# A change to a kernel

A Trainium2 kernel in raw Bass. Each change is traced through the code before it is run; then its result is given, and at the end why.

## The inputs

From the reference program:

~~~python
kernel_name = 'mk_metaformer_d1_conv_nhwc512_r4_15d77f'
_drawn_inputs = setup_inputs
def setup_inputs(seed: int=0):
    np.random.seed(seed)
    _w = jnp.asarray
    def _rec_inputs():
        import jax
        import jax.numpy as jnp
        _gk = jax.random.key(seed)
        x = -0.000125 + 0.9999 * jax.random.normal(jax.random.fold_in(_gk, 1), (16, 16, 16, 128), jnp.float32)
        return x
    x = _rec_inputs()
    def _L0_conv_setup():
        import jax, jax.numpy as jnp
        import numpy as np
        GROUPS = 8
        STRIDES = (1, 1)
        DILATION = (1, 1)
        key = jax.random.key(seed)
        k1, k2, k3 = jax.random.split(key, 3)
        inputs = jax.random.normal(k1, (16, 16, 16, 128), dtype=jnp.float32)
        kernel = jax.random.normal(k2, (3, 3, 128 // GROUPS, 128), dtype=jnp.float32) * 0.05
        bias = jax.random.normal(k3, (128,), dtype=jnp.float32) * 0.05
        return {'inputs': inputs, 'kernel': kernel, 'bias': bias}
    _L0_conv_all = _L0_conv_setup()
    _L0_conv_in = {k: v for k, v in _L0_conv_all.items() if k in ('kernel', 'bias')}
    del _L0_conv_all
    def _L0_ffn_setup():
        import jax, jax.numpy as jnp
        import numpy as np
        B, S, D, H, E, K = (2, 512, 128, 256, 8, 2)
        def _moe(x, router_w, w_gate, w_up, w_down):
            bsz, seq, d = x.shape
            flat = x.reshape(-1, d)
            logits = flat @ router_w.T
            topk_vals, topk_idx = jax.lax.top_k(logits, K)
            topk_w = jax.nn.softmax(topk_vals, axis=-1)
            s = flat.shape[0]
            dense_w = jnp.zeros((s, E), dtype=flat.dtype).at[jnp.arange(s)[:, None], topk_idx].add(topk_w)
            g = jnp.einsum('sd,edh->esh', flat, w_gate)
            u = jnp.einsum('sd,edh->esh', flat, w_up)
            y = jnp.einsum('esh,ehd->esd', jax.nn.silu(g) * u, w_down)
            out = jnp.einsum('esd,se->sd', y, dense_w)
            return out.reshape(bsz, seq, d)
        key = jax.random.key(seed)
        k1, k2, k3, k4, k5 = jax.random.split(key, 5)
        return {'x': jax.random.normal(k1, (B, S, D), dtype=jnp.float32), 'router_w': jax.random.normal(k2, (E, D), dtype=jnp.float32) * D ** (-0.5), 'w_gate': jax.random.normal(k3, (E, D, H), dtype=jnp.float32) * D ** (-0.5), 'w_up': jax.random.normal(k4, (E, D, H), dtype=jnp.float32) * D ** (-0.5), 'w_down': jax.random.normal(k5, (E, H, D), dtype=jnp.float32) * H ** (-0.5)}
    _L0_ffn_all = _L0_ffn_setup()
    _L0_ffn_in = {k: v for k, v in _L0_ffn_all.items() if k in ('router_w', 'w_gate', 'w_up', 'w_down')}
    del _L0_ffn_all
    return {'x': x, 'L0_conv_kernel': _L0_conv_in['kernel'], 'L0_conv_bias': _L0_conv_in['bias'], 'L0_ffn_router_w': _L0_ffn_in['router_w'], 'L0_ffn_w_gate': _L0_ffn_in['w_gate'], 'L0_ffn_w_up': _L0_ffn_in['w_up'], 'L0_ffn_w_down': _L0_ffn_in['w_down']}
def setup_inputs(seed=0):
    import zlib
    import numpy as np
    out = dict(_drawn_inputs(seed))
    spreads = {}
    factors = {}
    for name, (base, spread) in spreads.items():
        noise = np.random.default_rng([zlib.crc32(name.encode()), seed]).standard_normal(out[name].shape)
        drawn = base * np.exp(spread * noise) if base else spread * noise
        out[name] = jnp.asarray(drawn.astype(out[name].dtype))
    for name, factor in factors.items():
        out[name] = (out[name] * factor).astype(out[name].dtype)
    return out
~~~

## The kernel

This version passes the check below. Lines that stand in the diff are not repeated here, as marked.

~~~python
from contextlib import ExitStack
import numpy as np
import concourse.bass as bass
from concourse import mybir
ALU = mybir.AluOpType
ACT = mybir.ActivationFunctionType
F32 = mybir.dt.float32
F32R = mybir.dt.float32r
# ... lines 9 to 27 stand in the diff
            return ctx.enter_context(nc.sbuf_tensor(name, shape, dt))
        def sem(name):
            return ctx.enter_context(nc.semaphore(name))
# ... lines 31 to 51 stand in the diff
        bn1, bn2 = sb("bn1", [P, TT, 6]), sb("bn2", [P, TT, 6])
        mv1, mv2 = sb("mv1", [P, TT, 2]), sb("mv2", [P, TT, 2])
        ve1, ve2 = sb("ve1", [P, TT]), sb("ve2", [P, TT])
        rstd1, rstd2 = sb("rstd1", [P, TT]), sb("rstd2", [P, TT])
        logits = sb("logits", [P, TT, E])
        top = sb("top", [P, TT, E])
        topi = sb("topi", [P, TT, E], U32)
        gap = sb("gap", [P, TT])
        th = sb("th", [P, TT])
        w12 = sb("w12", [P, 2, TT])
        hot = sb("hot", [P, 2, E, TT])
        dense = sb("dense", [P, P])
        denseT = sb("denseT", [E * TT, P])
        wb = [sb(f"wb{b}", [P, E, N]) for b in range(2)]
        sg = sb("sg", [P, 2, J, N])
        hh = sb("hh", [P, 2, J, N])
# ... lines 68 to 80 stand in the diff
        wb_loaded = [sem(f"wb_loaded{q}") for q in range(WBQ)]
        ident_zeroed, ident_ready, consts_ready, own_ready = (
            sem("ident_zeroed"), sem("ident_ready"), sem("consts_ready"), sem("own_ready"))
        ckc_hi_ready, ckc_lo_ready = sem("ckc_hi_ready"), sem("ckc_lo_ready")
        neghalf_ready, iota_ready = sem("neghalf_ready"), sem("iota_ready")
        ck_hi_ready, ck_lo_ready = sem("ck_hi_ready"), sem("ck_lo_ready")
        rw_hi_ready, rw_lo_ready = sem("rw_hi_ready"), sem("rw_lo_ready")
        ew_hi_ready, ew_lo_ready = sem("ew_hi_ready"), sem("ew_lo_ready")
# ... lines 89 to 95 stand in the diff
        denseT_ps_ready, denseT_ready = sem("denseT_ps_ready"), sem("denseT_ready")
        passed = sem("passed")
# ... lines 98 to 114 stand in the diff
            def routing(n, b):
                sp.wait_ge(denseT_ready, n + 1)
                sp.sem_inc(passed, 1)
                sp.dma_start(wb_dram[bass.ds(n, 1), :].rearrange("a (r p) -> (a r) p", p=P),
                             denseT[:]).then_inc(wb_out, 16)
                sp.wait_ge(wb_out, 16 * n + 16)
                sp.sem_inc(passed, 1)
                if not isinstance(n, int) or n >= 2:
                    sp.wait_ge(yw_ready, E * (n - 1))
                    sp.sem_inc(passed, 1)
                for q in range(WBQ):
                    lo, hi = q * E * N // WBQ, (q + 1) * E * N // WBQ
                    src = wb_dram[bass.ds(n, 1), lo:hi]
# ... lines 128 to 136 stand in the diff
                    store(c - 1, 1 - b)
                if load:
                    sp.wait_ge(t_ready, c + 1)
                    sp.sem_inc(passed, 1)
                    load_x(c + 2, b)
            chunk(0, 0, first=True)
            with sp.Fori(0, (chunks - 4) // 2) as i:
                chunk(2 * i + 1, 1)
                chunk(2 * i + 2, 0)
            chunk(chunks - 3, 1)
# ... lines 147 to 153 stand in the diff
                for t in range(TT):
                    last = nc.tensor.transpose(dst[:, t * P:(t + 1) * P], src(t), ident[:])
                last.then_inc(done, 1)
            def product(dst, w_hi, w_lo, v_hi, v_lo, start, stop):
                nc.tensor.matmul(dst, w_hi, v_lo, start=start, stop=False)
                nc.tensor.matmul(dst, w_hi, v_hi, start=False, stop=False)
                return nc.tensor.matmul(dst, w_lo, v_hi, start=False, stop=stop)
            def transpose_xn(n):
# ... lines 162 to 185 stand in the diff
            def route(n, b):
                pe.wait_ge(z_hi_ready, n + 1)
                pe.wait_ge(z_lo_ready, n + 1)
                for t in range(TT):
                    dst = ps_a[:, t * E:(t + 1) * E]
                    cols = slice(t * P, (t + 1) * P)
                    nc.tensor.matmul(dst, z_lo[b][:, cols], rw_hi[:], start=True, stop=False)
                    nc.tensor.matmul(dst, z_hi[b][:, cols], rw_lo[:], start=False, stop=False)
                    last = nc.tensor.matmul(dst, z_hi[b][:, cols], rw_hi[:], start=False, stop=True)
                last.then_inc(logits_ready, 1)
# ... lines 196 to 204 stand in the diff
                    pe.wait_ge(ew_lo_ready, e + 1)
                if not first or e >= 1:
                    pe.wait_ge(sg_ready, 2 * u - 1 + j)
                product(ps_g[j][:], ew_hi[:, e, j, :], ew_lo[:, e, j, :], z_hi[b][:], z_lo[b][:],
                        True, True).then_inc(g_ready, 1)
                if not first or e >= 1:
                    pe.wait_ge(h_ready, 2 * u - 1 + j)
                product(ps_u[j][:], ew_hi[:, e, J + j, :], ew_lo[:, e, J + j, :], z_hi[b][:], z_lo[b][:],
                        True, True).then_inc(u_ready, 1)
            def down(u, e, ub, first=False):
                if not first or e >= 2:
                    pe.wait_ge(yw_ready, u - 1)
                for j in range(J):
                    pe.wait_ge(h_hi_ready, 2 * u + j + 1)
                    pe.wait_ge(h_lo_ready, 2 * u + j + 1)
                    last = product(ps_y[ub][:], ew_hi[:, e, 2 * J + j, :], ew_lo[:, e, 2 * J + j, :],
                                   h_hi[:, ub, j, :], h_lo[:, ub, j, :], j == 0, j == J - 1)
                last.then_inc(y_ready, 1)
            def chunk(c, b, first=False, last=False):
                n = c + 1
                for e in range(E):
                    u = c * E + e
                    gate_up(u, e, 0, b, first)
# ... lines 228 to 234 stand in the diff
                        route(n, 1 - b)
                    gate_up(u, e, 1, b, first)
                    if not first or e >= 1:
                        down(u - 1, (e - 1) % E, (e - 1) % 2, first)
                    if e == 1 and not last:
# ... lines 240 to 247 stand in the diff
                    nc.tensor.matmul(ps_y[0][:, 0:P], ident[:], ident[:], start=True, stop=True)
            keep_warm(12)
            transpose_xn(0)
            keep_warm(4)
# ... lines 252 to 258 stand in the diff
            pe.wait_ge(rw_hi_ready, 1)
            pe.wait_ge(rw_lo_ready, 1)
            route(0, 0)
            chunk(0, 0, first=True)
            with pe.Fori(0, (chunks - 2) // 2) as i:
                chunk(2 * i + 1, 1)
# ... lines 265 to 282 stand in the diff
            def pair_weight(n):
                act.wait_ge(gap_ready, n + 1)
                nc.scalar.activation(th[:], gap[:], ACT.Tanh, scale=0.5).then_inc(th_ready, 1)
            def dense_rows(n):
                act.wait_ge(denseT_ps_ready, n + 1)
                if not isinstance(n, int) or n >= 1:
                    act.wait_ge(wb_out, 16 * n)
                nc.scalar.copy(denseT[:], ps_b[0:E * TT, 0:P]).then_inc(denseT_ready, 1)
            def chunk(c, b, first=False, last=False):
                n = c + 1
                for e in range(E):
                    u, ub = c * E + e, e % 2
                    if e == 3 and not last:
                        conv_relu(n)
                    for j in range(J):
                        act.wait_ge(g_ready, 2 * u + j + 1)
                        if not first or e >= 2:
                            act.wait_ge(h_ready, 2 * u - 3 + j)
                        nc.scalar.activation(sg[:, ub, j, :], ps_g[j][:], ACT.Silu).then_inc(sg_ready, 1)
                        if e == 0 and j == 0:
                            dense_rows(c)
                        if e == 2 and j == 0 and not last:
                            pad_heads(n)
                        if e == 5 and j == 0 and not last:
                            z_heads(n, 1 - b)
                    for j in range(J):
                        act.wait_ge(h_ready, 2 * u + j + 1)
                        if not first or e >= 2:
                            act.wait_ge(y_ready, u - 1)
                        nc.scalar.copy(h_hi[:, ub, j, :], hh[:, ub, j, :]).then_inc(h_hi_ready, 1)
# ... lines 313 to 319 stand in the diff
            act.wait_ge(ck_loaded, 16)
            nc.scalar.copy(ckc_hi[:], ck[:]).then_inc(ckc_hi_ready, 1)
            act.wait_ge(consts_ready, 3)
            pad_heads(0)
            act.wait_ge(rw_loaded, 16)
            nc.scalar.copy(rw_hi[:], rw[:]).then_inc(rw_hi_ready, 1)
            def weight_heads(e):
                act.wait_ge(ew_loaded[e], 16)
                nc.scalar.copy(ew_hi[:, e], ew[:, e]).then_inc(ew_hi_ready, 1)
            for e in (0, 1, 2, 3):
                weight_heads(e)
            act.wait_ge(bias_loaded, 16)
            conv_relu(0)
            weight_heads(4)
            weight_heads(5)
            z_heads(0, 0)
            weight_heads(6)
            pair_weight(0)
            weight_heads(7)
            chunk(0, 0, first=True)
            with act.Fori(0, (chunks - 2) // 2) as i:
                chunk(2 * i + 1, 1)
                chunk(2 * i + 2, 0)
            chunk(chunks - 1, 1, last=True)
        @block.vector
# ... lines 345 to 351 stand in the diff
                    last = nc.vector.bn_aggr(mv[:, t, :], bn[:, t, :])
# ... lines 353 to 385 stand in the diff
                                        ).then_inc(z_lo_ready, 1)
            def top_two(n):
                s = n * STEPS + 2 * TT
                dve.wait_ge(logits_ready, n + 1)
                nc.vector.tensor_copy(logits[:], ps_a[:, 0:TT * E].rearrange(tile4, t=TT)).then_inc(dve_step, 1)
                dve.wait_ge(dve_step, s + 1)
                dve.sem_inc(passed, 1)
                for t in range(TT):
                    nc.vector.max(top[:, t, :], logits[:, t, :]).then_inc(dve_step, 1)
                dve.wait_ge(dve_step, s + 1 + TT)
                nc.vector.tensor_tensor(gap[:], top[:, :, 0], top[:, :, 1], ALU.subtract).then_inc(gap_ready, 1)
                for t in range(TT):
                    last = nc.vector.max_index(topi[:, t, :], top[:, t, :], logits[:, t, :])
                last.then_inc(dve_step, 1)
                dve.wait_ge(dve_step, s + 2 + TT)
                for k in range(2):
                    last = nc.vector.tensor_tensor(
                        hot[:, k], topi[:, :, k:k + 1].rearrange("p t o -> p o t").broadcast_to([P, E, TT]),
                        iota8[:].rearrange("p (e o) -> p e o", o=1).broadcast_to([P, E, TT]), ALU.is_equal)
                last.then_inc(dve_step, 1)
            def dense_weights(n):
                s = n * STEPS + 3 * TT
                dve.wait_ge(th_ready, n + 1)
                nc.vector.tensor_scalar(w12[:, 0, :], th[:], 0.5, 0.5, ALU.mult, ALU.add)
                nc.vector.tensor_scalar(w12[:, 1, :], th[:], -0.5, 0.5, ALU.mult, ALU.add).then_inc(dve_step, 1)
                dve.wait_ge(dve_step, s + 4)
                for k in range(2):
                    last = nc.vector.tensor_tensor(hot[:, k], hot[:, k],
                                                   w12[:, k:k + 1, :].broadcast_to([P, E, TT]), ALU.mult)
                last.then_inc(dve_step, 1)
                dve.wait_ge(dve_step, s + 5)
                nc.vector.tensor_tensor(dense[:, 0:E * TT], hot[:, 0].rearrange("p e t -> p (e t)"),
                                        hot[:, 1].rearrange("p e t -> p (e t)"), ALU.add).then_inc(dense_ready, 1)
            def weigh(c, b, e, first=False):
                u, ub = c * E + e, e % 2
# ... lines 421 to 445 stand in the diff
                        nc.vector.tensor_tensor(hh[:, ub, j, :], ps_u[j][:], sg[:, ub, j, :], ALU.mult
                                                ).then_inc(h_ready, 1)
                        if e == 0 and j == 0 and not last:
                            stats_x(n, 1 - b)
# ... lines 450 to 456 stand in the diff
                        dense_weights(n)
                    for j in range(J):
                        dve.wait_ge(h_hi_ready, 2 * u + j + 1)
                        nc.vector.tensor_tensor(h_lo[:, ub, j, :], hh[:, ub, j, :],
                                                h_hi[:, ub, j, :].bitcast(F32), ALU.subtract).then_inc(h_lo_ready, 1)
# ... lines 462 to 468 stand in the diff
                        weigh(c, b, e - 1, first)
# ... lines 470 to 485 stand in the diff
            spread(ck_lo, ckc_lo[:], ck_lo_ready)
            dve.wait_ge(consts_ready, 3)
            pad_tails(0)
# ... lines 489 to 495 stand in the diff
            dense_weights(0)
            chunk(0, 0, first=True)
            with dve.Fori(0, (chunks - 2) // 2) as i:
                chunk(2 * i + 1, 1)
# ... lines 500 to 506 stand in the diff
            def inverse_std(mv, eps, ve, rstd, before, done):
                pool.sem_inc(passed, 1)
                nc.gpsimd.tensor_scalar(ve[:], mv[:, :, 1], 1.0, eps, ALU.mult, ALU.add).then_inc(pool_step, 1)
                pool.wait_ge(pool_step, before + 1)
                nc.gpsimd.tensor_tensor(rstd[:], ve[:], neghalf[:], ALU.pow).then_inc(done, 1)
            def rstd_x(n):
                pool.wait_ge(mv1_ready, n + 1)
                inverse_std(mv1, EPS_CONV, ve1, rstd1, n * STEPS, rstd1_ready)
            def rstd_t(n):
# ... lines 516 to 525 stand in the diff
                    if e == 0 and not last:
# ... lines 527 to 533 stand in the diff
            def weight_tails(e):
                pool.wait_ge(ew_hi_ready, e + 1)
                nc.gpsimd.tensor_tensor(ew_lo[:, e], ew[:, e], ew_hi[:, e].bitcast(F32), ALU.subtract
                                        ).then_inc(ew_lo_ready, 1)
            nc.gpsimd.memset(ident[:], 0.0).then_inc(ident_zeroed, 1)
            nc.gpsimd.memset(neghalf[:], -0.5).then_inc(neghalf_ready, 1)
# ... lines 540 to 552 stand in the diff
            nc.gpsimd.memset(pad_lo[:].bitcast(F32), 0.0).then_inc(consts_ready, 1)
            nc.gpsimd.memset(dense[:], 0.0).then_inc(consts_ready, 1)
            nc.gpsimd.iota(iota8[:], pattern=[[1, E]], base=0, channel_multiplier=0,
                           allow_small_or_imprecise_dtypes=True).then_inc(iota_ready, 1)
            for e in (0, 1, 2):
                weight_tails(e)
# ... lines 559 to 565 stand in the diff
                chunk(2 * i + 2, 0)
            chunk(chunks - 1, 1, last=True)
            accumulate(chunks - 1, 1, E - 1)
def kernel(x, L0_conv_kernel, L0_conv_bias, L0_ffn_router_w, L0_ffn_w_gate, L0_ffn_w_up, L0_ffn_w_down):
# ... lines 570 to 579 stand in the diff
            + [down.reshape(E, J, P, P).transpose(2, 0, 1, 3)], axis=2),
    }
    arrays = {k: np.ascontiguousarray(a) for k, a in arrays.items()}
# ... lines 583 to 588 stand in the diff
~~~

## The check

Each version is built for the chip and then run in the instruction-level simulator with its race detector on. The run must end, and the outputs must be finite and agree with the reference within bounds. A version can fail by a data race, a semaphore race, a deadlock, NaN or inf, wrong values, a read of memory that it has not written, or a refusal by the build. The simulator fills memory that was never written with NaN and refuses most reads of bytes that still belong to an earlier tile.

## Change 1, to the kernel above

~~~diff
--- before.py
+++ after.py
@@ -9,19 +9,21 @@
 U32 = mybir.dt.uint32
 P = 128
 IMG, HH, WW = 2, 16, 16
+PAIRS = HH // 2
 N = IMG * HH * WW
 TT = N // P
 E = 8
 J = 2
-TAPS = 9
 GROUPS = 8
 GC = P // GROUPS
+CH = 2
+HC = P // CH
+HG = GROUPS // CH
+BANDS = 2 * 3
 EPS_CONV, EPS_FFN = 1e-6, 1e-5
 WBQ = 4
-def metaformer_moe(nc, x, conv_k, conv_b, router_t, expert_w, out):
-    chunks = x.shape[0] // IMG
-    x_tok = x.rearrange("b h w c -> (b h w) c").rearrange("(n t p) c -> n p t c", t=TT, p=P)
-    out_tok = out.rearrange("b h w c -> (b h w) c").rearrange("(n t p) c -> n p t c", t=TT, p=P)
+def metaformer_moe(nc, x_rows, x_cols, conv_k, conv_b, router_t, expert_w, out_cols):
+    chunks = x_rows.shape[0]
     wb_dram = nc.dram_tensor("wb_dram", [chunks, E * N], F32, kind="Internal").ap()
     with ExitStack() as ctx:
         def sb(name, shape, dt=F32):
@@ -31,21 +33,23 @@
         ident = sb("ident", [P, P])
         iota8 = sb("iota8", [P, E])
         neghalf = sb("neghalf", [P, TT])
-        bias = sb("bias", [P, 1])
-        ck = sb("ck", [P, TAPS, GC])
-        ckc_hi, ckc_lo = sb("ckc_hi", [P, TAPS, GC], F32R), sb("ckc_lo", [P, TAPS, GC])
-        own = sb("own", [P, GROUPS, GC])
-        ck_hi, ck_lo = sb("ck_hi", [P, TAPS, P], F32R), sb("ck_lo", [P, TAPS, P], F32R)
+        bias = sb("bias", [P, CH])
+        ck = sb("ck", [P, CH * BANDS * 2, GC])
+        ckc_hi, ckc_lo = sb("ckc_hi", [P, CH * BANDS * 2, GC], F32R), sb("ckc_lo", [P, CH * BANDS * 2, GC])
+        own8 = sb("own8", [P, GROUPS, GC])
+        own = sb("own", [P, HG, GC])
+        ck_hi, ck_lo = sb("ck_hi", [P, CH * BANDS, P], F32R), sb("ck_lo", [P, CH * BANDS, P], F32R)
         rw = sb("rw", [P, E])
         rw_hi, rw_lo = sb("rw_hi", [P, E], F32R), sb("rw_lo", [P, E], F32R)
         ew = sb("ew", [P, E, 3 * J, P])
         ew_hi, ew_lo = sb("ew_hi", [P, E, 3 * J, P], F32R), sb("ew_lo", [P, E, 3 * J, P], F32R)
         xt = [sb(f"xt{b}", [P, TT, P]) for b in range(2)]
-        xn = sb("xn", [P, TT, P])
-        pad_hi = sb("pad_hi", [P, IMG, HH + 2, WW + 2], F32R)
-        pad_lo = sb("pad_lo", [P, IMG, HH + 2, WW + 2], F32R)
+        xc = [sb(f"xc{b}", [P, N]) for b in range(2)]
+        xn = sb("xn", [P, CH * IMG, P])
+        pad_hi = sb("pad_hi", [P, CH * IMG, PAIRS + 1, WW + 2], F32R)
+        pad_lo = sb("pad_lo", [P, CH * IMG, PAIRS + 1, WW + 2], F32R)
         relu = sb("relu", [P, N])
-        tt = [sb(f"tt{b}", [P, TT, P]) for b in range(2)]
+        tc = sb("tc", [P, N])
         zn = sb("zn", [P, TT, P])
         z_hi = [sb(f"z_hi{b}", [P, N], F32R) for b in range(2)]
         z_lo = [sb(f"z_lo{b}", [P, N], F32R) for b in range(2)]
@@ -68,13 +72,14 @@
         h_hi, h_lo = sb("h_hi", [P, 2, J, N], F32R), sb("h_lo", [P, 2, J, N], F32R)
         yw = sb("yw", [P, 2, N])
         acc = [sb(f"acc{b}", [P, N]) for b in range(2)]
-        res = sb("res", [P, TT, P])
         ps_g = [ctx.enter_context(nc.psum_tensor(f"ps_g{j}", [P, N], F32)) for j in range(J)]
         ps_u = [ctx.enter_context(nc.psum_tensor(f"ps_u{j}", [P, N], F32)) for j in range(J)]
         ps_y = [ctx.enter_context(nc.psum_tensor(f"ps_y{b}", [P, N], F32)) for b in range(2)]
         ps_a = ctx.enter_context(nc.psum_tensor("ps_a", [P, N], F32))
         ps_b = ctx.enter_context(nc.psum_tensor("ps_b", [P, N], F32))
+        conv_ps = [ps_b, ps_a]
         x_loaded = [sem(f"x_loaded{b}") for b in range(2)]
+        xc_loaded = [sem(f"xc_loaded{b}") for b in range(2)]
         ck_loaded, bias_loaded, rw_loaded = sem("ck_loaded"), sem("bias_loaded"), sem("rw_loaded")
         ew_loaded = [sem(f"ew_loaded{q}") for q in range(E)]
         wb_out, out_stored = sem("wb_out"), sem("out_stored")
@@ -89,7 +94,7 @@
         mv1_ready, xn_ready, xnT_ready = sem("mv1_ready"), sem("xn_ready"), sem("xnT_ready")
         rstd1_ready, rstd2_ready = sem("rstd1_ready"), sem("rstd2_ready")
         pad_hi_ready, pad_lo_ready, conv_ready = sem("pad_hi_ready"), sem("pad_lo_ready"), sem("conv_ready")
-        relu_ready, reluT_ready, t_ready = sem("relu_ready"), sem("reluT_ready"), sem("t_ready")
+        relu_ready, t_ready, t_rows_ready = sem("relu_ready"), sem("t_ready"), sem("t_rows_ready")
         mv2_ready, zn_ready, znT_ready = sem("mv2_ready"), sem("zn_ready"), sem("znT_ready")
         z_hi_ready, z_lo_ready, logits_ready = sem("z_hi_ready"), sem("z_lo_ready"), sem("logits_ready")
         gap_ready, th_ready, dense_ready = sem("gap_ready"), sem("th_ready"), sem("dense_ready")
@@ -98,17 +103,24 @@
         dve_step, pool_step = sem("dve_step"), sem("pool_step")
         g_ready, u_ready, sg_ready, h_ready = sem("g_ready"), sem("u_ready"), sem("sg_ready"), sem("h_ready")
         h_hi_ready, h_lo_ready, y_ready = sem("h_hi_ready"), sem("h_lo_ready"), sem("y_ready")
-        yw_ready, acc_ready, accT_ready, res_ready = sem("yw_ready"), sem("acc_ready"), sem("accT_ready"), sem("res_ready")
-        img = "p (b h w) -> p b h w"
+        yw_ready, acc_ready = sem("yw_ready"), sem("acc_ready")
+        parities = [(slice(0, HC), 0), (slice(HC, P), 1)]
+        banded = "p (q j w) -> p q j w"
         tile4 = "p (t c) -> p t c"
         block = ctx.enter_context(nc.Block())
         @block.sync
         def _(sp):
             def load_x(n, b):
-                sp.dma_start(xt[b][:], x_tok[bass.ds(n, 1)].rearrange("a p t c -> p (a t) c")
+                sp.dma_start(xt[b][:], x_rows[bass.ds(n, 1)].rearrange("a p t c -> p (a t) c")
                              ).then_inc(x_loaded[b], 16)
+                if not isinstance(n, int) or n >= 1:
+                    load_xc(n, b)
+            def load_xc(n, b):
+                sp.dma_start(xc[b][:], x_cols[bass.ds(n, 1)].rearrange("a p m -> (a p) m")).then_inc(xc_loaded[b], 16)
             load_x(0, 0)
             for e in range(E):
+                if e == 1:
+                    load_xc(0, 0)
                 if e == 2:
                     load_x(1, 1)
                 sp.dma_start(ew[:, e], expert_w[:, e]).then_inc(ew_loaded[e], 16)
@@ -128,9 +140,11 @@
                     sp.dma_start(wb[b][:, q * E // WBQ:(q + 1) * E // WBQ, :].rearrange("p e n -> p (e n)"),
                                  src.broadcast_to([P, hi - lo])).then_inc(wb_loaded[q], 16)
             def store(n, b):
-                sp.wait_ge(res_ready, n + 1)
+                sp.wait_ge(acc_ready, E * (n + 1))
                 sp.sem_inc(passed, 1)
-                sp.dma_start(out_tok[bass.ds(n, 1)].rearrange("a p t c -> p (a t) c"), res[:]).then_inc(out_stored, 16)
+                sp.wait_ge(out_stored, 16 * (n + 1))
+                sp.sem_inc(passed, 1)
+                sp.dma_start(out_cols[bass.ds(n, 1)].rearrange("a p m -> (a p) m"), acc[b][:]).then_inc(out_stored, 16)
             def chunk(c, b, first=False, last=False, load=True):
                 routing(c, b)
                 if not first:
@@ -147,7 +161,7 @@
             chunk(chunks - 2, 0, load=False)
             chunk(chunks - 1, 1, load=False)
             store(chunks - 1, 1)
-            sp.wait_ge(out_stored, 16 * chunks)
+            sp.wait_ge(out_stored, 16 * (chunks + 1))
         @block.tensor
         def _(pe):
             def transposes(dst, src, done):
@@ -162,24 +176,24 @@
                 pe.wait_ge(xn_ready, n + 1)
                 if not isinstance(n, int) or n >= 1:
                     pe.wait_ge(gap_ready, n)
-                transposes(ps_a, lambda t: xn[:, t, :], xnT_ready)
+                transposes(ps_a, lambda q: xn[:, q, :], xnT_ready)
             def conv(n):
                 pe.wait_ge(pad_hi_ready, n + 1)
                 pe.wait_ge(pad_lo_ready, n + 1)
                 if not isinstance(n, int) or n >= 1:
                     pe.wait_ge(denseT_ready, n)
-                dst = ps_b[:].rearrange(img, b=IMG, h=HH)
-                for k in range(TAPS):
-                    dy, dx = divmod(k, 3)
-                    v_hi = pad_hi[:, :, dy:dy + HH, dx:dx + WW]
-                    v_lo = pad_lo[:, :, dy:dy + HH, dx:dx + WW]
-                    last = product(dst, ck_hi[:, k, :], ck_lo[:, k, :], v_hi, v_lo, k == 0, k == TAPS - 1)
-                last.then_inc(conv_ready, 1)
-            def transpose_relu(n):
-                pe.wait_ge(relu_ready, n + 1)
-                if not isinstance(n, int) or n >= 2:
-                    pe.wait_ge(res_ready, n - 1)
-                transposes(ps_a, lambda t: relu[:, t * P:(t + 1) * P], reluT_ready)
+                for h in range(CH):
+                    dst = conv_ps[h][:, 0:N // CH].rearrange(banded, q=IMG, j=PAIRS)
+                    for k in range(BANDS):
+                        below, dx = divmod(k, 3)
+                        part = (slice(None), slice(h * IMG, (h + 1) * IMG), slice(below, below + PAIRS), slice(dx, dx + WW))
+                        w = h * BANDS + k
+                        last = product(dst, ck_hi[:, w, :], ck_lo[:, w, :], pad_hi[part], pad_lo[part],
+                                       k == 0, k == BANDS - 1)
+                    last.then_inc(conv_ready, 1)
+            def transpose_t(n):
+                pe.wait_ge(t_ready, n + 1)
+                transposes(ps_a, lambda t: tc[:, t * P:(t + 1) * P], t_rows_ready)
             def transpose_zn(n):
                 pe.wait_ge(zn_ready, n + 1)
                 transposes(ps_b, lambda t: zn[:, t, :], znT_ready)
@@ -196,9 +210,6 @@
             def transpose_dense(n):
                 pe.wait_ge(dense_ready, n + 1)
                 nc.tensor.transpose(ps_b[:, 0:P], dense[:], ident[:]).then_inc(denseT_ps_ready, 1)
-            def transpose_acc(n, b):
-                pe.wait_ge(acc_ready, (E - 1) * (n + 1))
-                transposes(ps_a, lambda t: acc[b][:, t * P:(t + 1) * P], accT_ready)
             def gate_up(u, e, j, b, first):
                 if first:
                     pe.wait_ge(ew_hi_ready, e + 1)
@@ -228,7 +239,7 @@
                     if e == 0:
                         transpose_dense(c)
                     if e == 3 and not last:
-                        transpose_relu(n)
+                        transpose_t(n)
                     if e == 5 and not last:
                         transpose_zn(n)
                     if e == 6 and not last:
@@ -240,8 +251,6 @@
                         transpose_xn(n)
                     if e == 2 and not last:
                         conv(n)
-                    if e == 2 and not first:
-                        transpose_acc(c - 1, 1 - b)
             pe.wait_ge(ident_ready, 1)
             def keep_warm(times):
                 for _ in range(times):
@@ -252,7 +261,7 @@
             pe.wait_ge(ck_hi_ready, 1)
             pe.wait_ge(ck_lo_ready, 1)
             conv(0)
-            transpose_relu(0)
+            transpose_t(0)
             keep_warm(16)
             transpose_zn(0)
             keep_warm(4)
@@ -265,18 +274,25 @@
                 chunk(2 * i + 2, 0)
             chunk(chunks - 1, 1, last=True)
             down(chunks * E - 1, E - 1, 1)
-            transpose_acc(chunks - 1, 1)
         @block.scalar
         def _(act):
             def pad_heads(n):
                 act.wait_ge(xnT_ready, n + 1)
-                nc.scalar.copy(pad_hi[:, :, 1:1 + HH, 1:1 + WW],
-                               ps_a[:].rearrange(img, b=IMG, h=HH)).then_inc(pad_hi_ready, 1)
+                for rows, par in parities:
+                    last = nc.scalar.copy(pad_hi[rows, :, par:par + PAIRS, 1:1 + WW],
+                                          ps_a[rows, :].rearrange(banded, q=CH * IMG, j=PAIRS))
+                last.then_inc(pad_hi_ready, 1)
             def conv_relu(n):
-                act.wait_ge(conv_ready, n + 1)
-                if not isinstance(n, int) or n >= 1:
-                    act.wait_ge(reluT_ready, n)
-                nc.scalar.activation(relu[:], ps_b[:], ACT.Relu, bias=bias[:, 0:1]).then_inc(relu_ready, 1)
+                if not isinstance(n, int) or n >= 1:
+                    act.wait_ge(t_ready, n)
+                for h in range(CH):
+                    act.wait_ge(conv_ready, CH * n + h + 1)
+                    for rows, par in parities:
+                        last = nc.scalar.activation(
+                            relu[h * HC:(h + 1) * HC, :].rearrange("p (b k m) -> p b k m", b=IMG, k=2)[:, :, par, :],
+                            conv_ps[h][rows, 0:N // CH].rearrange("p (b m) -> p b m", b=IMG),
+                            ACT.Relu, bias=bias[rows, h:h + 1])
+                last.then_inc(relu_ready, 1)
             def z_heads(n, b):
                 act.wait_ge(znT_ready, n + 1)
                 nc.scalar.copy(z_hi[b][:], ps_b[:]).then_inc(z_hi_ready, 1)
@@ -313,7 +329,7 @@
                     if e == 6 and not last:
                         pair_weight(n)
             act.dma_start(ck[:], conv_k).then_inc(ck_loaded, 16)
-            act.dma_start(bias[:], conv_b.rearrange("(c a) -> c a", a=1)).then_inc(bias_loaded, 16)
+            act.dma_start(bias[:], conv_b).then_inc(bias_loaded, 16)
             act.dma_start(rw[:], router_t).then_inc(rw_loaded, 16)
             act.wait_ge(neghalf_ready, 1)
             nc.scalar.activation(th[:], neghalf[:], ACT.Silu)
@@ -345,7 +361,7 @@
         def _(dve):
             def ln_stats(src, bn, mv, before, done):
                 for t in range(TT):
-                    nc.vector.bn_stats(bn[:, t, :], src[:, t, :]).then_inc(dve_step, 1)
+                    nc.vector.bn_stats(bn[:, t, :], src(t)).then_inc(dve_step, 1)
                 dve.wait_ge(dve_step, before + TT)
                 dve.sem_inc(passed, 1)
                 for t in range(TT):
@@ -353,33 +369,41 @@
                 last.then_inc(done, 1)
             def ln_apply(src, mv, rstd, dst, done):
                 for t in range(TT):
-                    last = nc.vector.tensor_scalar(dst[:, t, :], src[:, t, :], mv[:, t, 0:1], rstd[:, t:t + 1],
+                    last = nc.vector.tensor_scalar(dst(t), src(t), mv[:, t, 0:1], rstd[:, t:t + 1],
                                                    ALU.subtract, ALU.mult)
                 last.then_inc(done, 1)
             def normalise_x(n, b):
                 dve.wait_ge(rstd1_ready, n + 1)
                 if not isinstance(n, int) or n >= 1:
                     dve.wait_ge(xnT_ready, n)
-                ln_apply(xt[b], mv1, rstd1, xn, xn_ready)
-            def normalise_t(n, b):
+                ln_apply(lambda t: xt[b][:, t, :].rearrange("p (h c) -> p h c", h=CH), mv1, rstd1,
+                         lambda t: xn[:].rearrange("p (h b) (k c) -> p h b k c", h=CH, k=2)[:, :, t // 2, t % 2, :],
+                         xn_ready)
+            def normalise_t(n):
                 dve.wait_ge(rstd2_ready, n + 1)
                 if not isinstance(n, int) or n >= 1:
                     dve.wait_ge(znT_ready, n)
-                ln_apply(tt[b], mv2, rstd2, zn, zn_ready)
+                ln_apply(lambda t: ps_a[:, t * P:(t + 1) * P], mv2, rstd2, lambda t: zn[:, t, :], zn_ready)
             STEPS = 3 * TT + 5
             def stats_x(n, b):
                 dve.wait_ge(x_loaded[b], 8 * n + 16 - 8 * b)
-                ln_stats(xt[b], bn1, mv1, n * STEPS, mv1_ready)
+                ln_stats(lambda t: xt[b][:, t, :], bn1, mv1, n * STEPS, mv1_ready)
             def pad_tails(n):
                 dve.wait_ge(pad_hi_ready, n + 1)
-                nc.vector.tensor_tensor(pad_lo[:, :, 1:1 + HH, 1:1 + WW], ps_a[:].rearrange(img, b=IMG, h=HH),
-                                        pad_hi[:, :, 1:1 + HH, 1:1 + WW].bitcast(F32), ALU.subtract
-                                        ).then_inc(pad_lo_ready, 1)
+                for rows, par in parities:
+                    part = (rows, slice(None), slice(par, par + PAIRS), slice(1, 1 + WW))
+                    last = nc.vector.tensor_tensor(pad_lo[part], ps_a[rows, :].rearrange(banded, q=CH * IMG, j=PAIRS),
+                                                   pad_hi[part].bitcast(F32), ALU.subtract)
+                last.then_inc(pad_lo_ready, 1)
             def residual(n, b):
-                dve.wait_ge(reluT_ready, n + 1)
-                nc.vector.tensor_tensor(tt[b][:], ps_a[:].rearrange(tile4, t=TT), xt[b][:], ALU.add).then_inc(t_ready, 1)
-                dve.wait_ge(t_ready, n + 1)
-                ln_stats(tt[b], bn2, mv2, n * STEPS + TT, mv2_ready)
+                dve.wait_ge(relu_ready, n + 1)
+                dve.wait_ge(xc_loaded[b], 8 * n + 16 - 8 * b)
+                if not isinstance(n, int) or n >= 1:
+                    dve.wait_ge(acc_ready, E * (n - 1) + 1)
+                nc.vector.tensor_tensor(tc[:], relu[:], xc[b][:], ALU.add).then_inc(t_ready, 1)
+            def stats_t(n):
+                dve.wait_ge(t_rows_ready, n + 1)
+                ln_stats(lambda t: ps_a[:, t * P:(t + 1) * P], bn2, mv2, n * STEPS + TT, mv2_ready)
             def z_tails(n, b):
                 dve.wait_ge(z_hi_ready, n + 1)
                 nc.vector.tensor_tensor(z_lo[b][:], ps_b[:], z_hi[b][:].bitcast(F32), ALU.subtract
@@ -421,25 +445,15 @@
                 if e % (E // WBQ) == 0:
                     dve.wait_ge(wb_loaded[e * WBQ // E], 16 * c + 16)
                 dve.wait_ge(y_ready, u + 1)
-                if e == 0 and not first:
-                    dve.wait_ge(accT_ready, c)
-                if e == 1 and not first:
-                    dve.wait_ge(acc_ready, (E - 1) * c)
-                if e >= 3:
-                    dve.wait_ge(acc_ready, (E - 1) * c + e - 2)
-                dst = acc[b][:] if e == 0 else yw[:, ub, :]
-                nc.vector.tensor_tensor(dst, ps_y[ub][:], wb[b][:, e, :], ALU.mult).then_inc(yw_ready, 1)
-            def result(n, b):
-                dve.wait_ge(accT_ready, n + 2)
-                if not isinstance(n, int) or n >= 1:
-                    dve.wait_ge(out_stored, 16 * n)
-                nc.vector.tensor_tensor(res[:], ps_a[:].rearrange(tile4, t=TT), tt[b][:], ALU.add).then_inc(res_ready, 1)
+                if not first or e >= 2:
+                    dve.wait_ge(acc_ready, u - 1)
+                nc.vector.tensor_tensor(yw[:, ub, :], ps_y[ub][:], wb[b][:, e, :], ALU.mult).then_inc(yw_ready, 1)
             def chunk(c, b, first=False, last=False):
                 n = c + 1
                 for e in range(E):
                     u, ub = c * E + e, e % 2
-                    if e == 3 and not first:
-                        result(c - 1, 1 - b)
+                    if e == 3 and not last:
+                        residual(n, 1 - b)
                     for j in range(J):
                         dve.wait_ge(sg_ready, 2 * u + j + 1)
                         dve.wait_ge(u_ready, 2 * u + j + 1)
@@ -450,7 +464,7 @@
                         if e == 2 and j == 0 and not last:
                             pad_tails(n)
                     if e == 4 and not last:
-                        normalise_t(n, 1 - b)
+                        normalise_t(n)
                     if e == 5 and not last:
                         z_tails(n, 1 - b)
                     if e == 7 and not last:
@@ -462,7 +476,7 @@
                     if e == 0 and not last:
                         normalise_x(n, 1 - b)
                     if e == 3 and not last:
-                        residual(n, 1 - b)
+                        stats_t(n)
                     if e == 6 and not last:
                         top_two(n)
                     if e >= 1:
@@ -470,16 +484,16 @@
                     elif not first:
                         weigh(c - 1, 1 - b, E - 1)
             dve.wait_ge(x_loaded[0], 16)
-            ln_stats(xt[0], bn1, mv1, 0, mv1_ready)
+            ln_stats(lambda t: xt[0][:, t, :], bn1, mv1, 0, mv1_ready)
             def spread(dst, src, done):
                 nc.vector.tensor_tensor(
-                    dst[:].rearrange("p k (g o) -> p k g o", g=GROUPS),
-                    src.rearrange("p k (g o) -> p k g o", g=1).broadcast_to([P, TAPS, GROUPS, GC]),
-                    own[:].rearrange("p (k g) o -> p k g o", k=1).broadcast_to([P, TAPS, GROUPS, GC]),
+                    dst[:].rearrange("p k (a g o) -> p (k a) g o", a=2, g=HG),
+                    src.rearrange("p k (g o) -> p k g o", g=1).broadcast_to([P, CH * BANDS * 2, HG, GC]),
+                    own[:].rearrange("p (k g) o -> p k g o", k=1).broadcast_to([P, CH * BANDS * 2, HG, GC]),
                     ALU.mult).then_inc(done, 1)
             dve.wait_ge(ckc_hi_ready, 1)
             nc.vector.tensor_tensor(ckc_lo[:], ck[:], ckc_hi[:].bitcast(F32), ALU.subtract).then_inc(ckc_lo_ready, 1)
-            dve.wait_ge(own_ready, 3)
+            dve.wait_ge(own_ready, 4)
             spread(ck_hi, ckc_hi[:].bitcast(F32), ck_hi_ready)
             normalise_x(0, 0)
             dve.wait_ge(ckc_lo_ready, 1)
@@ -489,7 +503,8 @@
             dve.wait_ge(rw_hi_ready, 1)
             nc.vector.tensor_tensor(rw_lo[:], rw[:], rw_hi[:].bitcast(F32), ALU.subtract).then_inc(rw_lo_ready, 1)
             residual(0, 0)
-            normalise_t(0, 0)
+            stats_t(0)
+            normalise_t(0)
             z_tails(0, 0)
             dve.wait_ge(iota_ready, 1)
             top_two(0)
@@ -500,7 +515,6 @@
                 chunk(2 * i + 2, 0)
             chunk(chunks - 1, 1, last=True)
             weigh(chunks - 1, 1, E - 1)
-            result(chunks - 1, 1)
         @block.gpsimd
         def _(pool):
             STEPS = 2
@@ -516,10 +530,15 @@
                 pool.wait_ge(mv2_ready, n + 1)
                 inverse_std(mv2, EPS_FFN, ve2, rstd2, n * STEPS + 1, rstd2_ready)
             def accumulate(c, b, e):
-                pool.wait_ge(yw_ready, c * E + e + 1)
-                if e >= 2:
-                    pool.wait_ge(acc_ready, (E - 1) * c + e - 1)
-                nc.gpsimd.tensor_tensor(acc[b][:], acc[b][:], yw[:, e % 2, :], ALU.add).then_inc(acc_ready, 1)
+                u = c * E + e
+                pool.wait_ge(yw_ready, u + 1)
+                if e == 0:
+                    if not isinstance(c, int) or c >= 1:
+                        pool.wait_ge(out_stored, 16 * c)
+                else:
+                    pool.wait_ge(acc_ready, u)
+                nc.gpsimd.tensor_tensor(acc[b][:], tc[:] if e == 0 else acc[b][:], yw[:, e % 2, :], ALU.add
+                                        ).then_inc(acc_ready, 1)
             def chunk(c, b, first=False, last=False):
                 n = c + 1
                 for e in range(E):
@@ -527,7 +546,7 @@
                         rstd_x(n)
                     if e == 3 and not last:
                         rstd_t(n)
-                    if e >= 2:
+                    if e >= 1:
                         accumulate(c, b, e - 1)
                     if e == 0 and not first:
                         accumulate(c - 1, 1 - b, E - 1)
@@ -540,13 +559,15 @@
             pool.wait_ge(ident_zeroed, 1)
             nc.gpsimd.affine_select(out=ident[:], in_=ident[:], compare_op=ALU.not_equal, fill=1.0, base=0,
                                     pattern=[[-1, P]], channel_multiplier=1).then_inc(ident_ready, 1)
-            nc.gpsimd.memset(own[:], 1.0).then_inc(own_ready, 1)
+            nc.gpsimd.memset(own8[:], 1.0).then_inc(own_ready, 1)
             pool.wait_ge(own_ready, 1)
-            nc.gpsimd.affine_select(out=own[:], in_=own[:], compare_op=ALU.is_ge, fill=0.0, base=0,
+            nc.gpsimd.affine_select(out=own8[:], in_=own8[:], compare_op=ALU.is_ge, fill=0.0, base=0,
                                     pattern=[[-GC, GROUPS], [0, GC]], channel_multiplier=1).then_inc(own_ready, 1)
             pool.wait_ge(own_ready, 2)
-            nc.gpsimd.affine_select(out=own[:], in_=own[:], compare_op=ALU.is_ge, fill=0.0, base=GC - 1,
+            nc.gpsimd.affine_select(out=own8[:], in_=own8[:], compare_op=ALU.is_ge, fill=0.0, base=GC - 1,
                                     pattern=[[GC, GROUPS], [0, GC]], channel_multiplier=-1).then_inc(own_ready, 1)
+            pool.wait_ge(own_ready, 3)
+            nc.gpsimd.tensor_tensor(own[:], own8[:, 0:HG], own8[:, HG:GROUPS], ALU.add).then_inc(own_ready, 1)
             pool.wait_ge(neghalf_ready, 1)
             rstd_x(0)
             nc.gpsimd.memset(pad_hi[:].bitcast(F32), 0.0).then_inc(consts_ready, 1)
@@ -559,7 +580,7 @@
             rstd_t(0)
             for e in range(3, E):
                 weight_tails(e)
-            pool.sem_inc(accT_ready, 1)
+            pool.sem_inc(out_stored, 16)
             chunk(0, 0, first=True)
             with pool.Fori(0, (chunks - 2) // 2) as i:
                 chunk(2 * i + 1, 1)
@@ -570,10 +591,17 @@
     import concourse.bacc as bacc
     from concourse.bass_utils import run_bass_kernel_spmd
     gate, up, down = (np.asarray(w) for w in (L0_ffn_w_gate, L0_ffn_w_up, L0_ffn_w_down))
+    x = np.asarray(x)
+    chunks = x.shape[0] // IMG
+    tokens = x.reshape(chunks, IMG, PAIRS, 2, WW, P).transpose(0, 1, 3, 2, 4, 5).reshape(chunks, TT, P, P)
+    taps = np.pad(np.asarray(L0_conv_kernel).reshape(3, 3, GC, CH, HG, GC), [(1, 1)] + [(0, 0)] * 5)
+    bands = np.stack([np.stack([np.stack([taps[2 * below + 2 - odd_in - odd_out] for odd_out in range(2)])
+                                for below in range(2)]) for odd_in in range(2)])
     arrays = {
-        "x": np.asarray(x),
-        "conv_k": np.asarray(L0_conv_kernel).reshape(TAPS, GC, GROUPS, GC).transpose(2, 1, 0, 3).reshape(P, TAPS, GC),
-        "conv_b": np.asarray(L0_conv_bias),
+        "x_rows": tokens.transpose(0, 2, 1, 3),
+        "x_cols": tokens.reshape(chunks, N, P).transpose(0, 2, 1),
+        "conv_k": bands.transpose(0, 6, 4, 5, 1, 3, 2, 7).reshape(P, CH * BANDS * 2, GC),
+        "conv_b": np.tile(np.asarray(L0_conv_bias).reshape(CH, HC).T, (2, 1)),
         "router_t": np.asarray(L0_ffn_router_w).T,
         "expert_w": np.concatenate(
             [w.reshape(E, P, J, P).transpose(1, 0, 2, 3) for w in (gate, up)]
@@ -583,6 +611,7 @@
     nc = bacc.Bacc("TRN2", target_bir_lowering=False, num_devices=1)
     args = [nc.dram_tensor(k, a.shape, mybir.dt.from_np(a.dtype), kind="ExternalInput").ap()
             for k, a in arrays.items()]
-    out = nc.dram_tensor("out", arrays["x"].shape, F32, kind="ExternalOutput").ap()
+    out = nc.dram_tensor("out", [chunks, P, N], F32, kind="ExternalOutput").ap()
     metaformer_moe(nc, *args, out)
-    return run_bass_kernel_spmd(nc, [arrays], core_ids=[0]).results[0]["out"]
+    cols = run_bass_kernel_spmd(nc, [arrays], core_ids=[0]).results[0]["out"]
+    return cols.reshape(chunks, P, IMG, 2, PAIRS, WW).transpose(0, 2, 4, 3, 5, 1).reshape(x.shape)
~~~

### Trace

1. Hunks in order.
- Constants: PAIRS=8, CH=2, HC=64, HG=4, BANDS=6; chunks=8.
- Buffers: bias [P,2]; ck [P,24,16]; own8, own; ck_hi/lo [P,12,128]; xc[2]; pad [P,4,9,18]; tc replaces tt[2]; res goes; conv_ps=[ps_b, ps_a].
- Semaphores: xc_loaded and t_rows_ready added; reluT_ready, accT_ready, res_ready removed.
- SP: load_xc; store reads acc[b], waits on acc_ready and out_stored; final wait 16*(chunks+1).
- PE: conv into two banks; transpose_t; transpose_acc removed.
- ACT: pad_heads and conv_relu split by parity; bias DMA.
- DVE: new xn layout; stats_t and normalise_t read ps_a; residual writes tc; weigh always writes yw; result removed; spread.
- Pool: accumulate seeds from tc; own; `sem_inc(out_stored, 16)`.
- Host: token order, bands, bias, output reshape.

2. SBUF per partition, in bytes. ew, ew_hi, ew_lo 3×24576=73728; wb 32768; sg, hh, h_hi, h_lo 32768; yw, acc 8192; z_hi, z_lo 8192; xt, xc 8192; xn, relu, tc, zn 8192; pads 2×2592=5184; ck_hi/lo 12288; ck, ckc 4608; own8, own 768; ident, dense, denseT 1536; small tiles about 1200. Total about 197,600, some 15 KiB under the ≈208 KiB that the Trainium skill, "SBUF — State Buffer", gives as usable. PSUM stays at eight banks.

3. Convolution layout. Token tile t = 2·image + parity; partition = pair·16 + w. normalise_x puts tile t, half h, into xn block 2h+image, columns parity·64+c. After the transpose partition = parity·64+c, free = (block, pair, w). pad_heads puts parity par, pair j at row par+j: even input row 2j at index j, odd row 2j+1 at index j+1. Output pair j reads index below+j, so the input row is 2(j+below)−odd_in and the output row 2j+odd_out; dy = 2·below+1−odd_in−odd_out, and +1 for the padding gives `2 * below + 2 - odd_in - odd_out`, range 0..4 of 5 padded taps. It matches. bands has axes (odd_in, below, odd_out, dx, ci, h, g, co); the transpose gives partition (odd_in, g, ci) and free (h, below, dx, odd_out), co. spread's `(k a) g o` gives weight columns odd_out·64+g·16+co. own = own8[g]+own8[g+4] is 1 where (p mod 64)//16 = g. bias[par·64+c, h] = b[64h+c]. relu columns (image, parity, pair·16+w) agree with x_cols, and the output transpose (0,2,4,3,5,1) undoes that order. Borders (index 8 for parity 0, index 0 for parity 1) keep the memset zeros.

4. Operand legality. conv_relu reads partitions `rows` and writes relu from partition 64h; input and bias both start at `rows`, at 0 or 64. The Trainium skill does not say whether ScalarE refuses an output start different from the input start. In pad_tails the single SBUF input and single PSUM input share `rows`. normalise_t and bn_stats each take one PSUM input. Pool touches tc, acc, yw, own8: all SBUF. Matmul outputs are 256 columns, inside one bank, each group opening with start=True.

5. Bank ps_a in chunk c, n=c+1. Users: transpose_xn(n) (PE e=1), pad_heads, pad_tails, conv h=1 (PE e=2), conv_relu, transpose_t (PE e=3), stats_t, normalise_t, route (PE e=6), top_two. transpose_xn waits gap_ready n, after the logits copy. conv waits pad_hi_ready and pad_lo_ready n+1; pad_tails waits pad_hi_ready, so ACT and DVE take turns. Those increments sit on the last of two instructions; the Trainium skill, "PSUM — Partial Sum Buffer", states ScalarE and VectorE queues are strict FIFO, and the two instructions touch disjoint partitions. transpose_t waits t_ready n+1, after relu_ready n+1. route waits z_hi_ready n+1, which follows znT_ready, zn_ready, normalise_t. Does conv_relu h=0 on ps_b collide with PE? PE is then writing ps_a; conv_ready counts 2n+1, 2n+2 give separate waits. ps_b next goes to transpose_zn, behind zn_ready, behind relu_ready. The chain is unbroken.

6. tc, single buffer. residual(n) waits acc_ready ≥ 8(n−1)+1. n=1: 1, accumulate(0,e=0). n=4: 25, accumulate(3,0). n=7: 49. acc_ready now has 8 increments a chunk, so this is the read of tc by the previous chunk. PE's read, transpose_t(n−1), is covered: DVE passed t_rows_ready n in stats_t(n−1) earlier. Pool's read of tc(c) comes after yw_ready 8c+1 and after Pool's rstd_t(c), which waited mv2_ready c+1, downstream of t_ready c+1. relu is rewritten only after `t_ready, n`.

7. xc and xt reloads. load_x(c+2,b) waits t_ready c+1. residual(c) is now the reader of xc[b] only; xt[b] was read by stats_x(c) and normalise_x(c), whose completion feeds xn_ready, xnT_ready, pad, conv, relu_ready and so t_ready c+1. xc_loaded values: n=0,b=0: 16; n=1,b=1: 16; n=2: 32; n=7: 64; one DMA in flight per semaphore.

8. acc and out_stored. Start 16 from Pool. store(n) waits 16(n+1): store(0) 16, store(3) 64 means stores 0..2 done. Each store is issued only after the previous landed, so counts are unambiguous. accumulate(c,0) waits 16c: c=1 the preset; c=2 32, store(0), last reader of acc[0]; c=7 112, store(5), last reader of acc[1]. Final wait 144 = 16+8·16. Is the preset ordered before the first DMA increment? store(0) waits for it. The DMA page's rule table asks for zero at first DMA use, so this is a small open risk. accumulate(c,0) has no acc_ready wait, but it writes the other buffer, whose last Pool write precedes the store it waits on.

9. yw. weigh(u) waits acc_ready u−1, that is accumulate(u−2), same slot: u=2 needs 1; u=8 needs 7; u=9 needs 8; u=63 needs 62. Slot e%2 equals u%2 as E is even.

10. Deadlock? DVE e=3 residual(n) needs accumulate(c,0), at Pool e=1, needing weigh(c,0) from DVE e=1 and store(c−2), issued in SP chunk c−1 after acc_ready 8(c−1). relu_ready comes from ACT at the start of e=3, needing conv at PE e=2, needing pad_tails at DVE e=2. ACT's silu at e=3, j=0 follows gate_up(3,0) before transpose_t; PE's transpose_t needs t_ready, and residual precedes DVE's e=3 loop and needs nothing later from PE. stats_t at the end of DVE e=3 follows h_hi waits, which need y_ready u−1 from PE e=2. Pool e=3: rstd_t waits mv2_ready, then accumulate(c,2); DVE's weigh(c,2) after stats_t needs accumulate(c,0) only; weigh(c,3) at e=4 needs accumulate(c,1), done at Pool e=2; normalise_t at e=4 needs rstd_t. SP: routing(c) precedes store(c−1), which needs accumulate(c−1,7) at Pool e=0, needing weigh(c−1,7) with older wb. Pool e=0: rstd_x(n) needs stats_x, xt loaded in SP chunk c−1. Prologue: own_ready 4 matches four increments; rstd_x(0) follows them. No cycle appears.

11. dve_step counts are unchanged: residual adds none, stats_t supplies the TT steps from n·STEPS+TT before top_two.

12. Weighing. No fault certain on any schedule was found; the values trace to t plus the weighted expert sum. Open risks are the cross-partition activation in conv_relu and the preset of out_stored. The riskiest new access is the overwrite of tc, closed by `dve.wait_ge(acc_ready, E * (n - 1) + 1)`. The version is expected to pass.

Verdict before the run: it passes the check (chance of passing: 77 in 100).

### Result

The version passed the check.

## Why change 1 passed

A near version failed with a data race:

~~~text
PsumBankConflict: PSUM bank conflict (core 0): Activation READ(ps_b) and the earlier PE WRITE(ps_b) both use PSUM bank 7, partitions 0-31, and nothing orders them: the earlier instruction is PE instruction #56 and engine Activation is only synchronized with PE instructions through #38.
Prior Instruction I-317 :  PE Matmult out=[dt.float32@ps_b_set+256:[[512, 128], [1, 256]]] in=[dt.float32r@pad_hi_set+344:[[648, 128], [162, 2], [18, 8], [1, 16]], dt.float32r@ck_lo_set+1408:[[1536, 128], [1, 128]]] start_tensor_calc=False stop_tensor_calc=True tile_size=(128, 128) tile_position=(0, 0)  update:S[conv_ready]++1
[cut]
~~~

From that version to this one:

~~~diff
--- before.py
+++ after.py
@@ -78,4 +78,5 @@
         ps_a = ctx.enter_context(nc.psum_tensor("ps_a", [P, N], F32))
         ps_b = ctx.enter_context(nc.psum_tensor("ps_b", [P, N], F32))
+        conv_ps = [ps_b, ps_a]
         x_loaded = [sem(f"x_loaded{b}") for b in range(2)]
         xc_loaded = [sem(f"xc_loaded{b}") for b in range(2)]
@@ -183,5 +184,5 @@
                     pe.wait_ge(denseT_ready, n)
                 for h in range(CH):
-                    dst = ps_b[:, h * N // CH:(h + 1) * N // CH].rearrange(banded, q=IMG, j=PAIRS)
+                    dst = conv_ps[h][:, 0:N // CH].rearrange(banded, q=IMG, j=PAIRS)
                     for k in range(BANDS):
                         below, dx = divmod(k, 3)
@@ -290,5 +291,5 @@
                         last = nc.scalar.activation(
                             relu[h * HC:(h + 1) * HC, :].rearrange("p (b k m) -> p b k m", b=IMG, k=2)[:, :, par, :],
-                            ps_b[rows, h * N // CH:(h + 1) * N // CH].rearrange("p (b m) -> p b m", b=IMG),
+                            conv_ps[h][rows, 0:N // CH].rearrange("p (b m) -> p b m", b=IMG),
                             ACT.Relu, bias=bias[rows, h:h + 1])
                 last.then_inc(relu_ready, 1)
~~~

The easiest place to break was the convolution's PSUM output, now two halves with one `conv_ready` increment each. ScalarE starts on half 0 after `act.wait_ge(conv_ready, CH * n + h + 1)`, value 1 for n=0, while TensorE is still writing half 1.

The near version put both halves in `ps_b`, at columns 0 to 255 and 256 to 511. Its message names the pair: I-317 writes `ps_b_set+256` with `ck_lo_set+1408`, which is weight 11 (11×128), the last matmul of half 1. ScalarE was synchronized only through PE #38; #56 is 18 later, the 6 bands × 3 matmuls of half 1.

The rule is in the Trainium skill, "PSUM — Partial Sum Buffer": two engines must not use one bank and quadrant at once, even on disjoint columns; trn2 raises `PSUM_COLLISION` and reads can return wrong data. The message agrees.

`conv_ps = [ps_b, ps_a]` gives half 1 its own bank, so the read of half 0 in `ps_b` overlaps TensorE writes only in other banks, half 1's writes to `ps_a` among them. That reuse of `ps_a` is ordered on both sides: `conv` waits `pad_hi_ready` and `pad_lo_ready` n+1, after the readers of the transposed `xn`, and `transpose_t` waits `t_ready` n+1, which follows `relu_ready` n+1.

The trace in hindsight. The forecast was right. Step 5 decided it: it asked whether `conv_relu` h=0 on `ps_b` collides with TensorE, found TensorE writing `ps_a`, and followed `ps_a` through each user. Step 12 ranked the overwrite of `tc` as the riskiest access; the near version shows the bank split mattered, and no version lacking the `tc` wait is shown.

Step 2's sizes of `sg`, `hh` and `wb` are printed and recount. Step 10 did not trace the printed wait `sp.wait_ge(yw_ready, E * (n - 1))` inside `routing`; for chunk c it needs only `weigh(c-2, 7)` and closes no cycle. The pass settles, for the build and simulator only, the partition-shifted activation of step 4 and the `out_stored` preset of step 8; neither was run on a chip.

To carry over. When a matmul result is split into parts that are signalled separately, check which PSUM bank each part uses: a reader of one part must not share a bank and quadrant with TensorE's write of the next when nothing orders the two, even on different columns. If a part borrows another bank, trace that bank's previous readers and next writer.
